# A change to a kernel

A Trainium2 kernel in raw Bass for eight cores. Each change is traced through the code before it is run; then its result is given, and at the end why.

## The inputs

The reference program's inputs, by name, type and shape, before any split over the cores:

~~~text
x: float32 [1, 1024, 128]
ctx_1024: float32 [1, 6404, 128]
g_xattn: float32 [2]
g_ffn: float32 [2]
L0_xattn_Wq: float32 [128, 128]
L0_xattn_Wk: float32 [128, 128]
L0_xattn_Wv: float32 [128, 128]
L0_xattn_gru_wih: float32 [384, 128]
L0_xattn_gru_whh: float32 [384, 128]
L0_xattn_gru_bih: float32 [384]
L0_xattn_gru_bhh: float32 [384]
L0_xattn_slot_norm_w: float32 [128]
L0_xattn_input_norm_w: float32 [128]
L0_ffn_centroids: float32 [64, 128]
L0_ffn_expert_biases: float32 [64]
L0_ffn_Ws_up: float32 [128, 64]
L0_ffn_Ws_down: float32 [64, 128]
L0_ffn_W_up: float32 [64, 128, 64]
L0_ffn_W_down: float32 [64, 64, 128]
L1_xattn_Wq: float32 [128, 1024]
L1_xattn_Wkv: float32 [128, 2048]
L1_xattn_Wo: float32 [1024, 128]
L1_xattn_ln_g: float32 [128]
L1_xattn_ln_b: float32 [128]
L1_ffn_w_router: float32 [128, 8]
L1_ffn_w_gating: float32 [128, 8]
L1_ffn_w_gate: float32 [8, 128, 512]
L1_ffn_w_up: float32 [8, 128, 512]
L1_ffn_w_down: float32 [8, 512, 128]
~~~

## The kernel

This version passes the check below. Parts that the changes do not touch are left out, as marked.

~~~python
import math
import concourse.bass as bass
from concourse import mybir
from contextlib import ExitStack
FP32 = mybir.dt.float32
BF16 = mybir.dt.bfloat16
FP16 = mybir.dt.float16
ALU = mybir.AluOpType
ACT = mybir.ActivationFunctionType
AX = mybir.AxisListType
NCORES = 8
P = 128
D = 128
T = 1024
TT = T // P
TO = T // NCORES
M = 6404
FULL = M // P
TAIL = M - FULL * P
UT = -(-M // P)
# ... lines 21 to 23 left out
INNER = HEADS * DH
# ... lines 25 to 28 left out
VAL_SCALE = float(2 ** 20)
SLOT_EPS = 1e-6
# ... lines 31 to 33 left out
CPE = F1 // P
CH1 = E1 * CPE
assert TO == P and T == INNER and CPE == GT
C_WIN, C_WSLOT, C_BIR, C_BIZ, C_BIN, C_BHR, C_BHZ, C_BHN, C_LNG, C_LNB = range(10)
def top(ap):
    return ap.bitcast(BF16).rearrange("p (n b) -> p b n", b=2)[:, 1, :]
def half(h):
    return slice(512 * h, 512 * h + 512)
def tile(i):
    return slice(P * i, P * i + P)
def keep_awake(k, pe, bank, n):
    for _ in range(n):
        pe.matmul(k.ps[:, bank, :], k.zero_h[:, 0:P], k.zero_h[:, :], start=True, stop=True)
class Chain:
    def __init__(self, eng, sem, base=0):
        self.eng, self.sem, self.n = eng, sem, base
    def __call__(self, ins):
        self.n = self.n + 1
        ins.then_inc(self.sem, 1)
        self.eng.wait_ge(self.sem, self.n)
class Core:
# ... lines 55 to 58 left out
    def sem(self, name):
        return self.ctx.enter_context(self.nc.semaphore(name))
def build(nc, a, out):
    with ExitStack() as stack:
        k = Core(nc, stack)
        k.x = k.sb("x_rows", [P, TT, D])
        k.cols = k.sb("cols_sb", [P, 10])
# ... lines 66 to 77 left out
        k.zbias_neg = k.sb("gru_z_bias_less", [P, 1])
# ... lines 79 to 82 left out
        k.n_t = k.sb("ctx_ln_t", [P, UT, 2, P], FP16)
# ... lines 84 to 87 left out
        k.norm_sems = [k.sem(f"own_norm_{n}") for n in ("root", "row", "turned", "ready", "dve")]
        k.ps = stack.enter_context(nc.psum_tensor("ps", [P, 8, 512], FP32))
        k.ld_x, k.ld_small, k.ld_slot_w, k.ld_w0, k.ld_join = (k.sem(f"ld_{n}") for n in ("x", "small", "slot_w", "w0", "join"))
        with ExitStack() as l0:
            k.slots = k.sb("slots_t", [P, T], FP32, l0)
# ... lines 93 to 96 left out
            k.pth = k.sb("ctx_rms_t_hi", [P, UT * P], FP16, l0)
            k.ptl = k.sb("ctx_rms_t_lo", [P, UT * P], FP16, l0)
# ... lines 99 to 103 left out
            with ExitStack() as at:
                slot_attention(k, at, q)
        with ExitStack() as rest:
            k.w1 = k.sb("ffn1_w", [P, CH1, 3 * P], FP32, rest)
            k.ld_w1 = k.sem("ld_w1")
# ... lines 109 to 115 left out
R = 4
class SlotQueries:
    def __init__(self, k, scope):
        self.k = k
        self.qh, self.ql = (k.sb(n, [P, T], FP16, scope) for n in ("slot_qh", "slot_ql"))
        self.e = k.sb("slot_exps", [P, R, T], FP32, scope)
        self.el = k.sb("slot_exps_lo", [P, R, T], FP16, scope)
        self.t = [self.e[:, n, :] for n in range(R)] + [
            self.el[:, n:n + 2, :].rearrange("p a n -> p (a n)").bitcast(FP32) for n in range(0, R, 2)]
        self.slots_ready, self.sq, self.q_ps, self.ss, self.log, self.root, self.scaled, self.high, self.low = (
            k.sem(f"sq_{n}") for n in ("slots", "sq", "q_ps", "ss", "log", "root", "scaled", "high", "low"))
    def products(self, pe, it, h, q_bank):
        pe.wait_ge(self.slots_ready, 2 * it + h + 1)
        pe.matmul(self.k.ps[:, q_bank, :], self.k.wqk[:, :], self.k.slots[:, half(h)], start=True, stop=True).then_inc(self.q_ps, 1)
    def mean_squares(self, pe, it, h, ss_bank):
        pe.wait_ge(self.sq, 2 * it + h - 1)
        pe.matmul(self.k.ps[:, ss_bank, :], self.k.mean_w[:, :], self.t[0][:, half(h)], start=True, stop=True).then_inc(self.ss, 1)
    def square(self, act, it, h):
        act.wait_ge(self.slots_ready, 2 * it + h + 1)
        act.activation(self.t[0][:, half(h)], self.k.slots[:, half(h)], ACT.Square).then_inc(self.sq, 1)
    def roots(self, act, it, ss_banks):
# ... lines 137 to 143 stand in the diff
        n = 2 * it + h - 1
        dve.wait_ge(self.root, n)
        dve.wait_ge(self.q_ps, n)
        dve.scalar_tensor_tensor(out=self.t[3][:, half(h)], in0=self.k.ps[:, q_bank, :], scalar=self.k.win_s[:, :],
                                 in1=self.t[2][:, half(h)], op0=ALU.mult, op1=ALU.mult).then_inc(self.scaled, 1)
    def highs(self, act, it):
        for h in range(2):
            act.wait_ge(self.scaled, 2 * it + h - 1)
            act.activation(self.qh[:, half(h)], self.t[3][:, half(h)], ACT.Copy).then_inc(self.high, 1)
    def lows(self, dve, it):
        for h in range(2):
            dve.wait_ge(self.high, 2 * it + h - 1)
            dve.tensor_tensor(self.ql[:, half(h)], self.t[3][:, half(h)], self.qh[:, half(h)], ALU.subtract).then_inc(self.low, 1)
def prologue(k, scope, a, q):
    nc, ps = k.nc, k.ps
# ... lines 159 to 162 left out
    x_st = k.sb("n0_stats", [P, TT, 6], FP32, scope)
    x_mv = k.sb("n0_mv", [P, TT, 2], FP32, scope)
    x_sc = k.sb("n0_scale", [P, 2, TT], FP32, scope)
    x_rt = k.sb("n0_root", [P, 2, TT], FP32, scope)
    x_ms = k.sb("n0_mean_squares", [P, TT], FP32, scope)
    x_rs = k.sb("n0_rms_scale", [P, 3, TT], FP32, scope)
# ... lines 169 to 177 left out
    xr = free[:, 5 * INNER:5 * INNER + TT * D].rearrange("p (i d) -> p i d", d=D)
    wvo_sum = k.sb("wvo_sum", [P, D], FP32, scope)
    bias_b = wqv_t[:, 0:TO]
    k.ld_ctx = [k.sem(f"ld_ctx{c}") for c in range(len(CHUNKS))]
    consts, ident_ready, x_stats, x_aggr, x_root, x_scaled, x_ready, x_turned, ms_ready, xr_scaled, xr_ready, xr_turned, xr_copied, q_ps, q_high, d_ch, p_ch = (
        k.sem(n) for n in ("consts", "ident", "x_stats", "x_aggr", "x_root", "x_scaled", "x_ready", "x_turned", "ms_ready", "xr_scaled", "xr_ready", "xr_turned", "xr_copied",
                         "pro_q_ps", "pro_q_high", "pro_dve", "pro_pool"))
    w_turned, wt_ready, w_ps, w_copied = (k.sem(f"sw_{n}") for n in ("turned", "wt", "ps", "copied"))
    stats_done, aggr_done, mask_ready, msq_ready, roots_done, scaled, p_act, p_pool, p_turned, pth_done, ptl_done = (
        k.sem(f"c_{n}") for n in ("stats", "aggr", "mask", "msq", "roots", "scaled", "p_act", "p_pool", "turned", "pth", "ptl"))
    win_ready = k.sem("win_ready")
    vo_ps, vo_done, qk_ps, qk_done, sum_ps, sum_done, bias_ready = (
        k.sem(f"join_{n}") for n in ("vo_ps", "vo", "qk_ps", "qk", "sum_ps", "sum", "bias"))
    groups = [[(g, min(g + GT, hi)) for g in range(lo, hi, GT)] for lo, hi in CHUNKS]
    flat = [g for chunk in groups for g in chunk]
    first = [sum(len(g) for g in groups[:c]) for c in range(len(CHUNKS) + 1)]
    NB = 4
    X_BANK, WT_BANK, W_BANK, XR_BANK, Q_BANK, SUM_BANK = 4, 6, 7, 6, 4, 6
    JOIN = {"vo": (6, 6), "qk": (4, 4)}
    small = ((k.cols, "cols"), (k.gates, "gates"), (k.cent, "cent_t"), (k.bias_e, "bias_e"), (k.rout, "rout_w"))
    LASTC = len(CHUNKS) - 1
    def joined(which, r):
        return [(odd, slice(DH * odd, DH * odd + DH), JOIN[which][r] + odd) for odd in range(2)]
# ... lines 201 to 204 left out
    with nc.Block() as block:
        @block.sync
        def _(sp):
            sp.dma_start(k.x[:, :, :], a["x"].rearrange("(i p) d -> p i d", p=P)).then_inc(k.ld_x, 16)
            body = a["ctx"][0, 0:FULL * P, :].rearrange("(p j) d -> p j d", j=FULL)
            for c, (lo, hi) in enumerate(CHUNKS):
# ... lines 211 to 221 left out
        def _(pool):
# ... lines 223 to 230 left out
            for c, (lo, hi) in enumerate(CHUNKS):
# ... lines 232 to 235 left out
                if c == 0:
                    pool.wait_ge(xr_scaled, 1)
                    for i in range(TT):
                        pool.tensor_scalar(xr[:, i, :], k.x[:, i, :], x_rs[:, 1, i:i + 1], x_rs[:, 2, i:i + 1],
                                           ALU.mult, ALU.add).then_inc(xr_ready, 1)
        @block.vector
        def _(dve):
# ... lines 243 to 246 left out
            dve.memset(k.eps6[:, :], SLOT_EPS).then_inc(consts, 1)
# ... lines 248 to 265 left out
            def stats(c):
# ... lines 267 to 276 left out
                dve.scalar_tensor_tensor(out=msq[:, 0, lo:hi], in0=msq[:, 0, lo:hi], scalar=1e-6, in1=mv[:, lo:hi, 1],
                                         op0=ALU.add, op1=ALU.add).then_inc(msq_ready, 1)
                dve.memset(k.rows[:, lo:hi, D], VAL_SCALE)
            def scales(c):
# ... lines 281 to 286 left out
                dve.tensor_scalar(rms_v[:, lo:hi], recips[:, 0, lo:hi], VAL_SCALE, None, ALU.mult).then_inc(scaled, 1)
# ... lines 288 to 290 left out
                ins = dve.tensor_scalar(k.lnm[:, lo:hi], k.lnm[:, lo:hi], -1.0, 1.0, ALU.mult, ALU.add)
# ... lines 292 to 295 left out
            def lows(c):
                for n in range(first[c], first[c + 1]):
                    lo, hi = flat[n]
                    at = slice(lo * P, hi * P)
                    dve.wait_ge(pth_done, n + 1)
                    dve.scalar_tensor_tensor(out=k.ptl[:, at], in0=ps[:, n % NB, 0:(hi - lo) * P], scalar=1.0 / VAL_SCALE,
                                             in1=k.pth[:, at], op0=ALU.mult, op1=ALU.subtract).then_inc(ptl_done, 1)
# ... lines 303 to 311 left out
            dve.tensor_scalar(k.win_s[:, :], k.cols[:, C_WIN:C_WIN + 1], SLOT_SCALE, None, ALU.mult).then_inc(win_ready, 1)
# ... lines 313 to 321 left out
            for h in range(2):
                dve.wait_ge(q_high, h + 1)
                dve.scalar_tensor_tensor(out=q.ql[:, half(h)], in0=ps[:, Q_BANK + h, :], scalar=k.win_s[:, :],
                                         in1=q.qh[:, half(h)], op0=ALU.mult, op1=ALU.subtract).then_inc(q.low, 1)
# ... lines 326 to 328 left out
        def _(pe):
            def turn(c):
                for n in range(first[c], first[c + 1]):
# ... lines 332 to 338 left out
                    for j in range(lo, hi):
                        ins = pe.transpose(ps[:, n % NB, tile(j - lo)], k.rows[:, j, 0:D], k.ident[:, :])
                    ins.then_inc(p_turned, 1)
            def join(which, lhs, rhs, r, done):
                for s in range(INNER // P // 2):
                    c = r * (INNER // P // 2) + s
                    for odd, at, b in joined(which, r):
                        ins = pe.matmul(ps[:, b, tile(s)], lhs[at, c, :], rhs[at, c, :], start=True, stop=True)
                ins.then_inc(done, 1)
            pe.wait_ge(ident_ready, 1)
            for h in range(2):
                for i in range(4 * h, 4 * h + 4):
                    pe.wait_ge(x_ready, i + 1)
                    ins = pe.transpose(ps[:, X_BANK + h, tile(i - 4 * h)], xn[:, i, :], k.ident[:, :])
                ins.then_inc(x_turned, 1)
# ... lines 354 to 362 left out
            for h in range(2):
                for i in range(4 * h, 4 * h + 4):
                    pe.wait_ge(xr_ready, i + 1)
                    ins = pe.transpose(ps[:, XR_BANK + h, tile(i - 4 * h)], xr[:, i, :], k.ident[:, :])
                ins.then_inc(xr_turned, 1)
            turn(1)
            pe.wait_ge(q.slots_ready, 2)
            for h in range(2):
                pe.wait_ge(xr_copied, h + 1)
                pe.matmul(ps[:, Q_BANK + h, :], k.wqk[:, :], q.t[0][:, half(h)], start=True, stop=True).then_inc(q_ps, 1)
# ... lines 373 to 377 left out
            pe.wait_ge(q.low, 2)
# ... lines 379 to 381 left out
            for c in range(INNER // P):
                ins = pe.matmul(ps[:, SUM_BANK, 0:D], wv_t[:, c, :], wo[:, c, :], start=c == 0, stop=c == INNER // P - 1)
            ins.then_inc(sum_ps, 1)
# ... lines 385 to 390 left out
        def _(act):
            act.preload_act_table(ACT.Sqrt)
            act.wait_ge(consts, 1)
            act.wait_ge(x_aggr, TT)
            act.activation(x_rt[:, 0, :], x_mv[:, :, 1], ACT.Sqrt, bias=k.eps5[:, :]).then_inc(x_root, 1)
            act.wait_ge(x_scaled, 1)
            for i in range(TT):
                act.activation(xn[:, i, :], k.x[:, i, :], ACT.Identity, bias=x_sc[:, 1, i:i + 1],
                               scale=x_sc[:, 0, i:i + 1]).then_inc(x_ready, 1)
            act.wait_ge(ms_ready, 1)
            act.activation(x_rt[:, 1, :], x_ms[:, :], ACT.Sqrt, bias=k.eps6[:, :]).then_inc(x_root, 1)
# ... lines 402 to 405 left out
            def rows(c):
                lo, hi = CHUNKS[c]
                act.wait_ge(scaled, c + 1)
                for j in range(lo, hi):
                    if not on_pool(j):
                        act.activation(k.rows[:, j, 0:D], k.rows[:, j, 0:D], ACT.Copy, scale=rms_v[:, j:j + 1]).then_inc(p_act, 1)
            def highs(c):
                for n in range(first[c], first[c + 1]):
                    lo, hi = flat[n]
                    act.wait_ge(p_turned, n + 1)
                    act.activation(k.pth[:, lo * P:hi * P], ps[:, n % NB, 0:(hi - lo) * P], ACT.Copy,
                                   scale=1.0 / VAL_SCALE).then_inc(pth_done, 1)
            def copy_joined(which, m, r, done, copied, **scale):
                act.wait_ge(done, r + 1)
                for odd, _, b in joined(which, r):
                    act.activation(heads_of(m, r, odd), ps[:, b, :].rearrange("p (s d) -> p s d", d=D), ACT.Copy,
                                   **scale).then_inc(copied, 1)
# ... lines 423 to 427 left out
            for h in range(2):
                act.wait_ge(x_turned, h + 1)
                act.activation(k.slots[:, half(h)], ps[:, X_BANK + h, :], ACT.Copy).then_inc(q.slots_ready, 1)
# ... lines 431 to 434 left out
            act.activation(k.wqk[:, :], ps[:, W_BANK, 0:D], ACT.Copy, scale=k.cols[:, C_WSLOT:C_WSLOT + 1]).then_inc(w_copied, 1)
# ... lines 436 to 438 left out
            act.activation(k.wvi[:, :], ps[:, W_BANK, 0:3 * D], ACT.Copy, scale=k.cols[:, C_WIN:C_WIN + 1]).then_inc(w_copied, 1)
            highs(0)
            for h in range(2):
                act.wait_ge(xr_turned, h + 1)
                act.activation(q.t[0][:, half(h)], ps[:, XR_BANK + h, :], ACT.Copy).then_inc(xr_copied, 1)
# ... lines 444 to 447 left out
            for h in range(2):
                act.wait_ge(q_ps, h + 1)
                act.activation(q.qh[:, half(h)], ps[:, Q_BANK + h, :], ACT.Copy, scale=k.win_s[:, :]).then_inc(q_high, 1)
            copy_joined("vo", k.wvo, 0, vo_ps, vo_done, scale=k.cols[:, C_LNG:C_LNG + 1])
# ... lines 452 to 454 left out
            act.preload_act_table(ACT.Exp)
            copy_joined("vo", k.wvo, 1, vo_ps, vo_done, scale=k.cols[:, C_LNG:C_LNG + 1])
# ... lines 457 to 460 left out
            copy_sum(1, k.o_const)
def slot_attention(k, scope, sq):
    nc, ps, slots = k.nc, k.ps, k.slots
    wvi = k.wvi
    whh = [k.slot_w[:, D * (6 + n):D * (7 + n)] for n in range(3)]
    qh, ql, e, el, t, slots_ready = sq.qh, sq.ql, sq.e, sq.el, sq.t, sq.slots_ready
    LEAD = 3
    CUT, LAST_CUT = 192, 608
    def cut(j):
        return CUT if j < UT - 2 else LAST_CUT
    mx, nb, sums, rec = (k.sb(f"slot_{n}", [P, R, 1], FP32, scope) for n in ("mx", "nb", "sums", "rec"))
    vh, vl = (k.sb(n, [P, R, D + 1], FP16, scope) for n in ("slot_vh", "slot_vl"))
    v32 = k.sb("slot_v32", [P, D + 1], FP32, scope)
    den = k.sb("slot_den", [P, 2, TT], FP32, scope)
# ... lines 475 to 481 stand in the diff
    u_dve, u_act, ut_ps, ut_sb, r_ps, z_ps, n_ps, r_ready, z_ready, zh_ready, rh_ready, n_ready, g_dve, own_turned = (
# ... lines 483 to 489 stand in the diff
    LN_COUNT = (23, 23, UT - 46)
    LN_TILES = [{(8 if it == LAST else 2) * n: sum(LN_COUNT[:it]) + n for n in range(LN_COUNT[it])} for it in range(NITER)]
    def own_only(it):
        return it == LAST
    def tiles(it):
        return range(1 if own_only(it) else TT)
    def halves(it):
# ... lines 497 to 504 stand in the diff
        return (0, 2, 6) if own_only(it) else (0, 2)
    def pair(it, j):
        return score_banks(it)[j % len(score_banks(it))]
    def ln_tile(it, j):
        return LN_TILES[it].get(j)
    def ln_bank(it):
        return 5 if own_only(it) else 7
    with nc.Block() as block:
        @block.tensor
        def _(pe):
            for it in range(NITER):
                n0, own = it * UT, own_only(it)
                if it:
                    sq.products(pe, it, 0, 2)
                    for h in range(2):
                        sq.mean_squares(pe, it, h, h)
                    sq.products(pe, it, 1, 3)
                def scores(j):
# ... lines 523 to 536 stand in the diff
                        if i == 0:
                            pe.wait_ge(vh_ready, n0 + j + 1)
                        pe.matmul(acc[i], top(e[:, q, tile(i)]), vh[:, q, :], start=False, stop=False, skip_group_check=True)
                    for i in tiles(it):
                        if i == 0:
                            pe.wait_ge(vl_ready, n0 + j + 1)
                        pe.matmul(acc[i], top(e[:, q, tile(i)]), vl[:, q, :], start=False, stop=False, skip_group_check=True)
                    for i in tiles(it):
                        if i == 0 and own:
                            pe.wait_ge(el_dve if j % 2 else el_pool, j // 2 + 1)
                        elif i == 0:
                            pe.wait_ge(el_ready, n0 + j + 1)
                        ins = pe.matmul(acc[i], el[:, q, tile(i)], vh[:, q, :], start=False, stop=False, skip_group_check=True)
                    ins.then_inc(pv_done, 1)
                def turn_ln(n):
# ... lines 552 to 554 left out
                    if n >= 1:
                        pe.wait_ge(nt_done, n)
                    pe.matmul(ps[:, ln_bank(it), 0:P], k.n_rows[:, n, 0, :], k.ident_h[:, :], start=True, stop=True)
                    pe.matmul(ps[:, ln_bank(it), P:2 * P], k.n_rows[:, n, 1, :], k.ident_h[:, :], start=True, stop=True).then_inc(nt_ps, 1)
                for n in [i % (1 if own else 3) for i in range(AWAKE if it else 3)]:
                    pe.matmul(ps[:, ACC + n, :], k.zero_h[:, 0:P], k.zero_h[:, :], start=True, stop=False, skip_group_check=True)
                width = halves(it)[0].stop
                def gate(bank, n, h, of_slots, first, stop):
                    lhs, rhs = (whh[n], slots) if of_slots else (wvi[:, n * D:n * D + D], t[4])
                    return pe.matmul(ps[:, bank + h, 0:width], lhs, rhs[:, halves(it)[h]], start=first, stop=stop)
                def early_gates(j):
                    if j in GATES_BESIDE:
                        bank, n = GATES_BESIDE[j]
                        pe.wait_ge(exp_done, n0 + j + 1)
                        for h in range(len(halves(it))):
                            gate(bank, n, h, True, True, False)
                for j in range(LEAD):
                    scores(j)
                if own:
                    for j in range(UT + 1):
                        if j + LEAD < UT:
                            scores(j + LEAD)
                        if j >= 1:
                            early_gates(j - 1)
                            values(j - 1)
                        turn_ln(ln_tile(it, j - 3))
                        if j >= UT - AWAKE_LAST:
                            pe.wait_ge(nt_done, UT)
                            keep_awake(k, pe, ln_bank(it), 1 if j + LEAD < UT else 3 if j < UT else AWAKE_LAST)
# ... lines 584 to 611 stand in the diff
        def _(act):
# ... lines 613 to 619 stand in the diff
                    sq.highs(act, it)
                def turned_ln(n):
                    if n is None:
                        return
                    act.wait_ge(nt_ps, n + 1)
                    act.activation(k.n_t[:, n, :, :], ps[:, ln_bank(it), 0:2 * P].rearrange("p (a n) -> p a n", a=2),
                                   ACT.Copy).then_inc(nt_done, 1)
                def ln_high(n):
                    if n is not None:
                        act.activation(k.n_rows[:, n, 0, :], k.rows[:, n, 0:D], ACT.Identity, bias=k.lnm[:, n:n + 1],
                                       scale=k.lnr[:, n:n + 1]).then_inc(nh_ready, 1)
                def exps(j):
                    b = pair(it, j)
                    act.wait_ge(nb_ready, n0 + j + 1)
                    if j >= R:
                        act.wait_ge(pv_done, n0 + j - R + 1)
                    act.activation(e[:, j % R, :].rearrange("p (h n) -> p h n", h=2), ps[:, b:b + 2, :],
                                   ACT.Exp, bias=nb[:, j % R, :], accum_out=sums[:, j % R, :]).then_inc(exp_done, 1)
                def rows_high(j):
                    act.wait_ge(rec_ready, n0 + j + 1)
                    act.activation(vh[:, j % R, :], k.rows[:, j, :], ACT.Copy, scale=rec[:, j % R, :]).then_inc(vh_ready, 1)
                if own:
# ... lines 642 to 644 left out
                        if j >= 1:
                            rows_high(j - 1)
                        turned_ln(ln_tile(it, j - 6))
                        ln_high(ln_tile(it, j))
                else:
                    for j in range(UT):
                        exps(j)
                        rows_high(j)
                        turned_ln(ln_tile(it, j - 4))
                        ln_high(ln_tile(it, j))
                act.preload_act_table(ACT.Sigmoid)
                if it == 0:
                    act.activation(k.tg[:, :], k.gates[:, :], ACT.Tanh)
                r, z, hn_r, n_t, u_t, z_not = t
                g0, width = gates_before(it), halves(it)[0].stop
# ... lines 660 to 670 stand in the diff
                    act.activation(u_t[:, at], ps[:, GN + h, 0:width], ACT.Copy).then_inc(ut_sb, 1)
                for h, at in enumerate(halves(it)):
                    act.wait_ge(r_ps, g0 + h + 1)
                    act.activation(r[:, at], ps[:, GR + h, 0:width], ACT.Sigmoid, bias=k.bsum[:, 0:1]).then_inc(r_ready, 1)
                    if h:
# ... lines 676 to 682 stand in the diff
        def _(pool):
            for it in range(NITER):
                n0, own = it * UT, own_only(it)
                def ln_low(n):
                    if n is None:
                        return
                    if n >= 1:
                        pool.wait_ge(nl_ready, n)
                    pool.tensor_scalar(n32[:, :], k.rows[:, n, 0:D], k.lnr[:, n:n + 1], k.lnm[:, n:n + 1],
                                       ALU.mult, ALU.add).then_inc(n32_ready, 1)
                    pool.wait_ge(n32_ready, n + 1)
                    pool.wait_ge(nh_ready, n + 1)
                    pool.tensor_tensor(k.n_rows[:, n, 1, :], n32[:, :], k.n_rows[:, n, 0, :], ALU.subtract).then_inc(nl_ready, 1)
                for j in range(UT):
                    q = j % R
                    if own:
                        if j >= R:
                            pool.wait_ge(pv_done, n0 + j - R + 1)
                        if j % 2 == 0:
                            pool.wait_ge(exp_done, n0 + j + 1)
                            pool.tensor_tensor(el[:, q, 0:TO], e[:, q, 0:TO], top(e[:, q, 0:TO]), ALU.subtract).then_inc(el_pool, 1)
                        if j:
                            pool.wait_ge(vl_ready, n0 + j)
                        pool.wait_ge(rec_ready, n0 + j + 1)
                        pool.tensor_scalar(v32[:, :], k.rows[:, j, :], rec[:, q, :], None, ALU.mult).then_inc(v32_ready, 1)
                        pool.wait_ge(v32_ready, j + 1)
                        pool.wait_ge(vh_ready, n0 + j + 1)
                        pool.tensor_tensor(vl[:, q, :], v32[:, :], vh[:, q, :], ALU.subtract).then_inc(vl_ready, 1)
                        ln_low(ln_tile(it, j))
                        continue
                    pool.wait_ge(exp_done, n0 + j + 1)
                    if j >= R:
                        pool.wait_ge(pv_done, n0 + j - R + 1)
                    at = slice(cut(j), T)
                    pool.tensor_tensor(el[:, q, at], e[:, q, at], top(e[:, q, at]), ALU.subtract).then_inc(el_ready, 1)
# ... lines 718 to 724 stand in the diff
            for it in range(NITER):
                n0, own = it * UT, own_only(it)
                if it:
                    for h in range(2):
                        sq.scale(dve, it, h, 2 + h)
                    sq.lows(dve, it)
                def shift(j):
                    q, b = j % R, pair(it, j)
                    dve.wait_ge(s_ready, n0 + j + 1)
                    m_chain(dve.tensor_reduce(mx[:, q, :], ps[:, b:b + 2, :], AX.XY, ALU.max))
                    if j >= R:
                        dve.wait_ge(exp_done, n0 + j - R + 1)
                    dve.tensor_scalar(nb[:, q, :], mx[:, q, :], -1.0, LIFT, ALU.mult, ALU.add).then_inc(nb_ready, 1)
                def scaled(j):
                    q = j % R
                    dve.wait_ge(exp_done, n0 + j + 1)
                    if j >= R:
                        dve.wait_ge(pv_done, n0 + j - R + 1)
                    dve.reciprocal(rec[:, q, :], sums[:, q, :]).then_inc(rec_ready, 1)
                    if own:
                        if j % 2:
                            dve.tensor_tensor(el[:, q, 0:TO], e[:, q, 0:TO], top(e[:, q, 0:TO]), ALU.subtract).then_inc(el_dve, 1)
                        return
                    at = slice(0, cut(j))
                    dve.tensor_tensor(el[:, q, at], e[:, q, at], top(e[:, q, at]), ALU.subtract)
                    dve.wait_ge(rec_ready, n0 + j + 1)
                    dve.wait_ge(vh_ready, n0 + j + 1)
                    dve.scalar_tensor_tensor(out=vl[:, q, :], in0=k.rows[:, j, :], scalar=rec[:, q, :],
                                             in1=vh[:, q, :], op0=ALU.mult, op1=ALU.subtract).then_inc(vl_ready, 1)
                ahead = 2 if own else 1
                for j in range(ahead):
                    shift(j)
                for j in range(UT):
                    if own:
                        scaled(j)
                    if j + ahead < UT:
# ... lines 761 to 791 stand in the diff
class OwnNorm:
    CHAINED = 4
    def __init__(self, k, scope, use):
        self.k, self.use = k, use
        self.xn = k.sb(f"n{use}_rows", [P, D], FP32, scope)
        self.st = k.sb(f"n{use}_st", [P, 6], FP32, scope)
        self.mv = k.sb(f"n{use}_mv", [P, 2], FP32, scope)
        self.sc = k.sb(f"n{use}_sc", [P, 2], FP32, scope)
        self.root = k.sb(f"n{use}_root", [P, 1], FP32, scope)
        self.root_ready, self.row_ready, self.turned, self.ready, self.d_ch = k.norm_sems
    def vector(self, dve):
        chain, k, mv, sc = Chain(dve, self.d_ch, self.CHAINED * (self.use - 1)), self.k, self.mv, self.sc
        chain(dve.bn_stats(self.st[:, :], k.x[:, 0, :]))
        chain(dve.bn_aggr(mv[:, :], self.st[:, :]))
        dve.wait_ge(self.root_ready, self.use)
        chain(dve.reciprocal(sc[:, 0:1], self.root[:, :]))
        chain(dve.scalar_tensor_tensor(out=sc[:, 1:2], in0=mv[:, 0:1], scalar=-1.0, in1=sc[:, 0:1], op0=ALU.mult, op1=ALU.mult))
        dve.tensor_scalar(self.xn[:, :], k.x[:, 0, :], sc[:, 0:1], sc[:, 1:2], ALU.mult, ALU.add).then_inc(self.row_ready, 1)
    AWAKE = 9
    def tensor(self, pe, bank):
        keep_awake(self.k, pe, bank, self.AWAKE)
        pe.wait_ge(self.row_ready, self.use)
        pe.transpose(self.k.ps[:, bank, 0:TO], self.xn[:, :], self.k.ident[:, :]).then_inc(self.turned, 1)
    def scalar(self, act, bank, after=ACT.Exp):
        act.wait_ge(self.d_ch, self.CHAINED * (self.use - 1) + 2)
        act.activation(self.root[:, :], self.mv[:, 1:2], ACT.Sqrt, bias=self.k.eps5[:, :]).then_inc(self.root_ready, 1)
        act.preload_act_table(after)
        act.wait_ge(self.turned, self.use)
        act.activation(self.k.xo_t[:, :], self.k.ps[:, bank, 0:TO], ACT.Copy).then_inc(self.ready, 1)
class FirstExperts:
    UP, TURN, Y = 0, 4, 6
    AHEAD = 4
    def __init__(self, k, scope):
# ... lines 825 to 828 left out
        self.up_ready, self.in_ready, self.h_ready, self.turned, self.ht_ready, self.down_done, self.cw_ready = (
            k.sem(f"f0_{n}") for n in ("up", "in", "h", "turned", "ht", "down", "cw"))
    def cols(self, g):
        return slice(0, len(self.groups[g]) * P)
    def up(self, pe, g):
# ... lines 834 to 836 left out
        out = self.k.ps[:, self.UP + g % self.AHEAD, self.cols(g)].rearrange("p (c n) -> p c n", n=P)
        pe.matmul(out, self.k.xo_t[:, :], self.k.w0[:, cs[0]:cs[-1] + 1, 0:P], start=True, stop=True).then_inc(self.up_ready, 1)
    def turn(self, pe, g):
# ... lines 840 to 842 left out
        for s, _ in enumerate(self.groups[g]):
            ins = pe.transpose(self.k.ps[:, self.TURN + g % 2, tile(s)], self.h[:, g % 2, tile(s)], self.k.ident[:, :])
        ins.then_inc(self.turned, 1)
    def down(self, pe, g):
        pe.wait_ge(self.ht_ready, g + 1)
        for s, c in enumerate(self.groups[g]):
            ins = pe.matmul(self.k.ps[:, self.Y, 0:D], self.ht[:, g % 2, tile(s)], self.k.w0[:, c, P:2 * P],
                            start=c == 0, stop=c == CH0 - 1)
        ins.then_inc(self.down_done, 1)
# ... lines 852 to 862 left out
    def scalar(self, act):
        ps, n = self.k.ps, len(self.groups)
        def inner(g):
# ... lines 866 to 868 left out
            act.activation(self.inner[:, g % 2, self.cols(g)], ps[:, self.UP + g % self.AHEAD, self.cols(g)], ACT.Silu).then_inc(self.in_ready, 1)
        def turned(g):
# ... lines 871 to 873 left out
            act.activation(self.ht[:, g % 2, self.cols(g)], ps[:, self.TURN + g % 2, self.cols(g)], ACT.Copy).then_inc(self.ht_ready, 1)
# ... lines 875 to 879 left out
    def vector(self, dve):
        for g, cs in enumerate(self.groups):
# ... lines 882 to 889 left out
def first_ffn(k, scope, a):
    nc, ps = k.nc, k.ps
# ... lines 892 to 896 left out
    aff_ready, e_ready, zero, d_ch = (k.sem(f"top_{n}") for n in ("aff", "exp", "zero", "dve"))
    NORM_BANK, AFF_BANK = 6, 7
    aff = ps[:, AFF_BANK, 0:E0]
    with nc.Block() as block:
# ... lines 901 to 914 left out
        def _(act):
            norm.scalar(act, NORM_BANK, ACT.Silu)
            act.wait_ge(d_ch, 1)
            act.activation(sig[:, :], aff, ACT.Tanh, scale=0.5).then_inc(e_ready, 1)
# ... lines 919 to 939 left out
class SecondExperts:
    GATE, UP, Y = 0, 2, 4
    def __init__(self, k, scope):
# ... lines 943 to 945 left out
        self.up_ready, self.in_ready, self.h_ready, self.down_done, self.summed, self.cw_ready = (
            k.sem(f"f1_{n}") for n in ("up", "in", "h", "down", "summed", "cw"))
    def up(self, pe, e):
# ... lines 949 to 951 left out
        for m, bank in enumerate((self.GATE, self.UP)):
            for s in range(CPE):
                ins = pe.matmul(k.ps[:, bank + e % 2, tile(s)], k.w1[:, CPE * e + s, tile(m)], k.xo_t[:, :], start=True, stop=True)
            ins.then_inc(self.up_ready, 1)
    def down(self, pe, e):
# ... lines 957 to 960 left out
        for s in range(CPE):
            ins = pe.matmul(k.ps[:, self.Y + e % 2, 0:D], self.h[:, e % 2, tile(s)], k.w1[:, CPE * e + s, tile(2)],
                            start=s == 0, stop=s == CPE - 1)
        ins.then_inc(self.down_done, 1)
# ... lines 965 to 977 left out
    def vector(self, dve):
# ... lines 979 to 985 left out
        def summed(e):
# ... lines 987 to 991 left out
            return dve.scalar_tensor_tensor(out=k.x[:, 0, :], in0=k.ps[:, self.Y + e % 2, 0:D], scalar=self.cw[:, e:e + 1],
                                            in1=k.x[:, 0, :], op0=ALU.mult, op1=ALU.add).then_inc(self.summed, 1)
# ... lines 994 to 999 left out
    nc, ps = k.nc, k.ps
# ... lines 1001 to 1051 left out
def cross_attention(k, scope):
    nc, ps = k.nc, k.ps
# ... lines 1054 to 1062 left out
    qh, ql = (k.sb(n, [P, 2, 512], FP16, scope) for n in ("q_shifted_hi", "q_shifted_lo"))
    e = k.sb("x_exps", [P, R, 512], FP32, scope)
    el = k.sb("x_exps_lo", [P, R, 512], FP16, scope)
# ... lines 1066 to 1074 left out
    SUM_STEP, SUM_HEADS = 3, 2
    DVE_EVERY = 4
    AWAKE, AWAKE_SUMS, AWAKE_END = 5, 4, 9
    def width(n):
# ... lines 1079 to 1104 left out
    s_ready, exp_done, pool_low, dve_low, pv_done = (k.sem(f"x_{n}") for n in ("s", "exp", "pool_low", "dve_low", "pv"))
    side_ready, side_free, kz_ready, qh_ready, ql_ready, o_copied, o_done, y_ch, d_ch = (
        k.sem(f"x_{n}") for n in ("side_ready", "side_free", "kz", "qh", "ql", "o_copied", "o_done", "y", "dve"))
    NORM_BANK, Q_BANK = 7, 0
    with nc.Block() as block:
        @block.tensor
        def _(pe):
            norm.tensor(pe, NORM_BANK)
            pe.wait_ge(norm.ready, norm.use)
            def queries(n):
                for i, h in enumerate(HEAD_GROUPS[n]):
                    ins = pe.matmul(ps[:, Q_BANK + n, tile(i)], k.wqk_h[:, h, :], k.xo_t[:, :], start=True, stop=True)
                ins.then_inc(qk_ps, 1)
            queries(0)
            def side(use):
# ... lines 1120 to 1123 left out
                if kind == "max":
# ... lines 1125 to 1127 left out
                    ins = pe.matmul(o[:, 0:(hi - lo) * P].rearrange("p (t n) -> p t n", n=P), q, k.n_t[:, lo:hi, 0, :],
                                    start=True, stop=True)
                    if g == G - 1:
                        at = (hi - lo) * P
                        ins = pe.matmul(o[:, at:at + TAIL], q, k.n_t[:, FULL, 0, P - TAIL:P], start=True, stop=True)
                elif kind == "shift":
                    pe.wait_ge(kz_ready, n + 1)
                    for i, h in enumerate(HEAD_GROUPS[n]):
                        ins = pe.matmul(o[:, tile(i)], kz[:, h, :], k.ident_h[:, :], start=True, stop=True)
                else:
                    pe.wait_ge(o_copied, n + 1)
                    for i, h in enumerate(heads_of_sum(n, m)):
                        ins = pe.matmul(o[:, (D + 1) * i:(D + 1) * (i + 1)], o_sum[:, tile(SUM_HEADS * m + i)],
# ... lines 1141 to 1152 left out
            def values(u):
                n, j = divmod(u, UT)
                q, w = u % R, width(n)
                if j == 0 and n >= 2:
                    pe.wait_ge(o_copied, n - 1)
                o, eh = ps[:, ACC + n % 2, 0:w], top(e[:, q, 0:w])
                pe.wait_ge(exp_done, u + 1)
                pe.matmul(o, k.n_rows[:, j, 0, :], eh, start=j == 0, stop=False)
                pe.matmul(o, k.n_rows[:, j, 1, :], eh, start=False, stop=False)
                pe.wait_ge(dve_low if is_dve(u) else pool_low, lows_till(u))
                pe.matmul(o, k.n_rows[:, j, 0, :], el[:, q, 0:w], start=False, stop=j == UT - 1).then_inc(pv_done, 1)
# ... lines 1164 to 1185 left out
        def _(act):
# ... lines 1187 to 1191 left out
            def high(n):
# ... lines 1193 to 1223 left out
        def _(dve):
# ... lines 1225 to 1258 left out
            def low(n):
# ... lines 1260 to 1326 left out
~~~

## The check

Each version is built for the chip and then run in the instruction-level simulator with its race detector on. The run must end, and the outputs must be finite and agree with the reference within bounds. A version can fail by a data race, a semaphore race, a deadlock, NaN or inf, wrong values, a read of memory that it has not written, or a refusal by the build. The simulator fills memory that was never written with NaN and refuses most reads of bytes that still belong to an earlier tile. The race detector takes semaphore waits and drains, with what follows from them, as order. Queue order serves between TensorE's matmuls and transposes, except in the row-tile case below; on another engine it does not order a compute instruction's write after an earlier compute instruction's read, whatever the distance. It also counts as data races, when nothing orders them, two engines on one PSUM bank and 32-partition quadrant, reads included; two matmuls from different row tiles of one tiling mode into one bank and quadrant; and two Pool instructions in which different Q7 cores both read or both write the same 16 partitions, the cores being counted from each operand's start partition. A wait on an engine's compute instruction covers its earlier compute instructions. Most reads of SBUF or PSUM bytes last written under another tensor's name are refused, padding included.

## Change 1, to the kernel above

~~~diff
--- before.py
+++ after.py
@@ -137,7 +137,6 @@
         for h in range(2):
             act.wait_ge(self.ss, 2 * it + h - 1)
             act.activation(self.t[1][:, half(h)], self.k.ps[:, ss_banks[h], :], ACT.Ln, bias=self.k.eps6[:, :]).then_inc(self.log, 1)
-        for h in range(2):
             act.wait_ge(self.log, 2 * it + h - 1)
             act.activation(self.t[2][:, half(h)], self.t[1][:, half(h)], ACT.Exp, scale=-0.5).then_inc(self.root, 1)
     def scale(self, dve, it, h, q_bank):
@@ -475,7 +474,7 @@
     n32 = k.sb("ctx_ln_f32", [P, D], FP32, scope)
     s_ready, nb_ready, exp_done, el_ready, rec_ready, vh_ready, vl_ready, pv_done, m_dve, v32_ready = (
         k.sem(f"sm_{n}") for n in ("s", "nb", "exp", "el", "rec", "vh", "vl", "pv", "dve", "v32"))
-    den_ready = k.sem("sg_den")
+    den_ready, zn_ready, nz_ready, acc_done = (k.sem(f"sg_{n}") for n in ("den", "zn", "nz", "acc"))
     el_dve, el_pool = k.sem("sm_el_dve"), k.sem("sm_el_pool")
     n32_ready, nh_ready, nl_ready, nt_ps, nt_done = (
         k.sem(f"cn_{n}") for n in ("n32", "nh", "nl", "nt_ps", "nt_done"))
@@ -483,7 +482,7 @@
         k.sem(f"sg_{n}") for n in ("u_dve", "u_act", "ut_ps", "ut_sb", "r_ps", "z_ps", "n_ps", "r", "z", "zh", "rh", "n", "dve", "own_turned"))
     ACC = 4
     acc = [ps[:, ACC + i // 3, (D + 1) * (i % 3):(D + 1) * (i % 3) + D + 1] for i in range(TT)]
-    AWAKE, AWAKE_GATES, AWAKE_LAST = 18, 10, 5
+    AWAKE, AWAKE_GATES, AWAKE_LAST = 9, 10, 5
     GR, GZ, GN, GH = 0, 2, 4, 6
     GATES_BESIDE = {UT - 2: (GZ, 1), UT - 1: (GR, 0)}
     LAST = NITER - 1
@@ -497,8 +496,11 @@
         return [slice(0, TO)] if own_only(it) else [half(0), half(1)]
     def gates_before(it):
         return 2 * it
+    def dens_before(it):
+        return 3 * it
     def u_on_act(i):
-        return i // 3 == 1
+        return i % 2 == 1
+    LAST_OF_BANK = (2, 5, 7)
     def u_before(it, on_act):
         return it * sum(u_on_act(i) == on_act for i in range(TT))
     def score_banks(it):
@@ -523,14 +525,37 @@
                     held = len(score_banks(it))
                     if j >= held:
                         pe.wait_ge(exp_done, n0 + j - held + 1)
+                    if j == 0 and it:
+                        for h in range(2):
+                            pe.wait_ge(sq.high, 2 * it + h - 1)
+                            o = ps[:, pair(it, j) + h, :]
+                            pe.matmul(o, k.pth[:, tile(j)], qh[:, half(h)], start=True, stop=False)
+                            pe.matmul(o, k.ptl[:, tile(j)], qh[:, half(h)], start=False, stop=False)
+                        for h in range(2):
+                            pe.wait_ge(sq.low, 2 * it + h + 1)
+                            ins = pe.matmul(ps[:, pair(it, j) + h, :], k.pth[:, tile(j)], ql[:, half(h)], start=False, stop=True)
+                        ins.then_inc(s_ready, 1)
+                        return
                     for h in range(2):
                         if j == 0:
-                            pe.wait_ge(sq.low, it * 2 + h + 1)
+                            pe.wait_ge(sq.low, h + 1)
                         o = ps[:, pair(it, j) + h, :]
                         pe.matmul(o, k.pth[:, tile(j)], qh[:, half(h)], start=True, stop=False)
                         pe.matmul(o, k.pth[:, tile(j)], ql[:, half(h)], start=False, stop=False)
                         ins = pe.matmul(o, k.ptl[:, tile(j)], qh[:, half(h)], start=False, stop=True)
                     ins.then_inc(s_ready, 1)
+                def last_values():
+                    j, q = UT - 1, (UT - 1) % R
+                    pe.wait_ge(vh_ready, n0 + j + 1)
+                    pe.wait_ge(vl_ready, n0 + j + 1)
+                    pe.wait_ge(el_ready, n0 + j + 1)
+                    for i in range(TT):
+                        pe.matmul(acc[i], top(e[:, q, tile(i)]), vh[:, q, :], start=False, stop=False, skip_group_check=True)
+                        pe.matmul(acc[i], top(e[:, q, tile(i)]), vl[:, q, :], start=False, stop=False, skip_group_check=True)
+                        ins = pe.matmul(acc[i], el[:, q, tile(i)], vh[:, q, :], start=False, stop=False, skip_group_check=True)
+                        if i in LAST_OF_BANK:
+                            ins.then_inc(acc_done, 1)
+                    pe.sem_inc(pv_done, 1)
                 def values(j):
                     q = j % R
                     for i in tiles(it):
@@ -584,28 +609,36 @@
                 else:
                     for j in range(UT):
                         early_gates(j)
-                        values(j)
+                        if j == UT - 1:
+                            last_values()
+                        else:
+                            values(j)
                         if j + LEAD < UT:
                             scores(j + LEAD)
                         turn_ln(ln_tile(it, j - 1))
-                    pe.wait_ge(nt_done, sum(LN_COUNT[:it + 1]))
-                    gate(GH, 2, 1, True, True, True)
                 for i in tiles(it):
-                    by_act = sum(u_on_act(m) for m in range(max(i + 1, 3 if i < 4 else 6)))
-                    pe.wait_ge(u_dve, u_before(it, False) + (1 if own else max(i + 1, 3 if i < 4 else 6) - by_act))
-                    if by_act and not own:
+                    copied = 1 if own else max(i + 1, 3 if i < 4 else 6)
+                    by_act = 0 if own else sum(u_on_act(m) for m in range(copied))
+                    pe.wait_ge(u_dve, u_before(it, False) + copied - by_act)
+                    if by_act:
                         pe.wait_ge(u_act, u_before(it, True) + by_act)
                     ins = pe.transpose(ps[:, GN + i // 4, tile(i % 4)], t[3][:, tile(i)], k.ident[:, :])
                     if i % 4 == 3 or own:
                         ins.then_inc(ut_ps, 1)
-                gate(GH, 2, 0, True, True, True)
+                if own:
+                    gate(GH, 2, 0, True, True, True)
+                else:
+                    pe.wait_ge(nt_done, sum(LN_COUNT[:it + 1]))
+                    gate(GH, 2, 1, True, True, True)
                 for h in range(len(halves(it))):
                     pe.wait_ge(ut_sb, gates_before(it) + h + 1)
                     gate(GR, 0, h, False, False, True).then_inc(r_ps, 1)
+                    if h == 0 and not own:
+                        gate(GH, 2, 0, True, True, True)
                     gate(GZ, 1, h, False, False, True).then_inc(z_ps, 1)
                     gate(GN, 2, h, False, True, True).then_inc(n_ps, 1)
-                pe.wait_ge(r_ready, gates_before(it) + 1)
-                keep_awake(k, pe, GR, AWAKE_GATES)
+                pe.wait_ge(z_ready, gates_before(it) + 1)
+                keep_awake(k, pe, GZ, AWAKE_GATES)
             pe.wait_ge(slots_ready, 2 * NITER + 1)
             pe.transpose(ps[:, 0, 0:P], slots[:, 0:TO], k.ident[:, :]).then_inc(own_turned, 1)
         @block.scalar
@@ -613,7 +646,7 @@
             for it in range(NITER):
                 n0, own = it * UT, own_only(it)
                 if it:
-                    act.preload_act_table(ACT.Ln)
+                    act.preload_act_table_set("natural_log_exp_and_others")
                     for h in range(2):
                         sq.square(act, it, h)
                     sq.roots(act, it, (0, 1))
@@ -660,11 +693,11 @@
                 last = len(halves(it)) - 1
                 def new(h, at):
                     act.wait_ge(rh_ready, g0 + h + 1)
-                    act.activation(n_t[:, at], hn_r[:, at], ACT.Tanh, bias=k.cols[:, C_BIN:C_BIN + 1]).then_inc(n_ready, 1)
+                    act.activation(ps[:, GR + h, 0:width], hn_r[:, at], ACT.Tanh, bias=k.cols[:, C_BIN:C_BIN + 1]).then_inc(n_ready, 1)
                 if not own:
-                    act.wait_ge(den_ready, it + 1)
                     for i in tiles(it):
                         if u_on_act(i):
+                            act.wait_ge(den_ready, dens_before(it) + i // 3 + 1)
                             act.activation(n_t[:, tile(i)], acc[i][:, 0:D], ACT.Copy, scale=den[:, 1, i:i + 1]).then_inc(u_act, 1)
                 for h, at in enumerate(halves(it)):
                     act.wait_ge(ut_ps, g0 + h + 1)
@@ -676,7 +709,6 @@
                         new(h - 1, halves(it)[h - 1])
                     act.wait_ge(z_ps, g0 + h + 1)
                     act.activation(z[:, at], ps[:, GZ + h, 0:width], ACT.Sigmoid, bias=k.bsum[:, 1:2]).then_inc(z_ready, 1)
-                    act.activation(z_not[:, at], ps[:, GZ + h, 0:width], ACT.Sigmoid, bias=k.zbias_neg[:, :], scale=-1.0)
                 new(last, halves(it)[last])
             act.preload_act_table(ACT.Sqrt)
         @block.gpsimd
@@ -718,7 +750,8 @@
                     ln_low(ln_tile(it, j))
                 for h, at in enumerate(halves(it)):
                     pool.wait_ge(z_ready, gates_before(it) + h + 1)
-                    pool.tensor_tensor(t[1][:, at], t[1][:, at], slots[:, at], ALU.mult).then_inc(zh_ready, 1)
+                    pool.tensor_scalar(t[5][:, at], t[1][:, at], -1.0, 1.0, ALU.mult, ALU.add).then_inc(zn_ready, 1)
+                    pool.tensor_tensor(t[3][:, at], t[1][:, at], slots[:, at], ALU.mult).then_inc(zh_ready, 1)
         @block.vector
         def _(dve):
             m_chain, g_chain = Chain(dve, m_dve), Chain(dve, g_dve)
@@ -761,31 +794,46 @@
                         shift(j + ahead)
                     if not own:
                         scaled(j)
-                r, zh, hn_r, n_t, u_t, z_not = t
+                r, z, hn_r, zh, u_t, z_not = t
+                n_t = zh
                 g0, width = gates_before(it), halves(it)[0].stop
-                dve.wait_ge(pv_done, n0 + UT)
                 for n in range(1 if own else 3):
+                    if own:
+                        dve.wait_ge(pv_done, n0 + UT)
+                    else:
+                        dve.wait_ge(acc_done, 3 * it + n + 1)
                     m = min(3, len(tiles(it)) - 3 * n)
+                    of = slice(3 * n, 3 * n + m)
                     sums_n = ps[:, ACC + n, 0:m * (D + 1)].rearrange("p (i d) -> p i d", d=D + 1)[:, :, D]
-                    ins = dve.tensor_scalar(den[:, 0, 3 * n:3 * n + m], sums_n, SLOT_EPS * VAL_SCALE, None, ALU.add)
-                g_chain(ins)
-                dve.reciprocal(den[:, 1, 0:len(tiles(it))], den[:, 0, 0:len(tiles(it))]).then_inc(den_ready, 1)
-                dve.wait_ge(den_ready, it + 1)
-                for i in tiles(it):
-                    if own or not u_on_act(i):
-                        dve.tensor_scalar(n_t[:, tile(i)], acc[i][:, 0:D], den[:, 1, i:i + 1], None, ALU.mult).then_inc(u_dve, 1)
+                    g_chain(dve.tensor_scalar(den[:, 0, of], sums_n, SLOT_EPS * VAL_SCALE, None, ALU.add))
+                    dve.reciprocal(den[:, 1, of], den[:, 0, of]).then_inc(den_ready, 1)
+                    dve.wait_ge(den_ready, dens_before(it) + n + 1)
+                    for i in range(3 * n, 3 * n + m):
+                        if own or not u_on_act(i):
+                            dve.tensor_scalar(n_t[:, tile(i)], acc[i][:, 0:D], den[:, 1, i:i + 1], None, ALU.mult).then_inc(u_dve, 1)
+                def less_z(h):
+                    dve.wait_ge(n_ready, g0 + h + 1)
+                    dve.wait_ge(zn_ready, g0 + h + 1)
+                    n = ps[:, GR + h, 0:width]
+                    dve.tensor_tensor(n, n, z_not[:, halves(it)[h]], ALU.mult).then_inc(nz_ready, 1)
+                def new_slots(h):
+                    dve.wait_ge(nz_ready, g0 + h + 1)
+                    dve.wait_ge(zh_ready, g0 + h + 1)
+                    at = halves(it)[h]
+                    dve.tensor_tensor(slots[:, at], ps[:, GR + h, 0:width], zh[:, at], ALU.add).then_inc(slots_ready, 1)
                 for h, at in enumerate(halves(it)):
                     dve.wait_ge(r_ready, g0 + h + 1)
                     g_chain(dve.scalar_tensor_tensor(out=hn_r[:, at], in0=ps[:, GH + h, 0:width],
                                                      scalar=k.cols[:, C_BHN:C_BHN + 1], in1=r[:, at],
                                                      op0=ALU.add, op1=ALU.mult))
+                    if h:
+                        less_z(h - 1)
                     dve.wait_ge(n_ps, g0 + h + 1)
                     dve.tensor_tensor(hn_r[:, at], ps[:, GN + h, 0:width], hn_r[:, at], ALU.add).then_inc(rh_ready, 1)
-                for h, at in enumerate(halves(it)):
-                    dve.wait_ge(n_ready, g0 + h + 1)
-                    g_chain(dve.tensor_tensor(hn_r[:, at], n_t[:, at], z_not[:, at], ALU.mult))
-                    dve.wait_ge(zh_ready, g0 + h + 1)
-                    dve.tensor_tensor(slots[:, at], hn_r[:, at], zh[:, at], ALU.add).then_inc(slots_ready, 1)
+                    if h:
+                        new_slots(h - 1)
+                less_z(len(halves(it)) - 1)
+                new_slots(len(halves(it)) - 1)
             dve.wait_ge(own_turned, 1)
             dve.scalar_tensor_tensor(out=k.x[:, 0, :], in0=ps[:, 0, 0:P], scalar=k.tg[:, 0:1], in1=k.x[:, 0, :],
                                      op0=ALU.mult, op1=ALU.add)
~~~

### Trace

1. Hunks, in order.
- `roots`: one loop, so Ln then Exp for each half (t[1], t[2], sems log and root).
- Semaphores: `den_ready` is joined by `zn_ready`, `nz_ready`, `acc_done`.
- `AWAKE` goes from 18 to 9.
- `dens_before(it)` = 3·it is new; `u_on_act` changes from `i // 3 == 1` to `i % 2 == 1`; `LAST_OF_BANK` is new.
- `scores(0)` for it ≥ 1: the ql products come last, into the two banks of the pair.
- `last_values`: tile order, `acc_done` at tiles 2, 5, 7, then `pe.sem_inc(pv_done, 1)`.
- PE tail: copy counts, place of the two GH gates, keep-awake on GZ behind `z_ready`.
- ACT: table set preload; tanh output into bank GR+h; per-bank den waits; `z_not` sigmoid removed.
- Pool: `z_not` into t[5], z·slots into t[3].
- DVE: denominators per bank, `less_z`, `new_slots` working on GR+h.

2. `roots`, it = 1. Half 0 waits ss ≥ 1, Ln, log ≥ 1, Exp; half 1 waits ss ≥ 2, Ln, log ≥ 2, Exp. PE makes both ss increments without needing root, so nothing circular appears. The halves are disjoint columns. `self.log` still covers the Ln to Exp read.

3. `scores(0)`, it = 1. Highs give sq.high 1 and 2, and the waits are `2 * it + h - 1` = 1, 2. The prologue increments q.low twice, so the waits 3 and 4 match `lows`. For each bank the first product has start=True and the last is the ql product; the two banks are separate, so no has_written bit is cleared in between. Banks 0 and 1 held mean squares, whose Ln reads precede root, scaled and high. The order holds.

4. `last_values`: UT = 51, so j = 50, q = 2. acc tiles 0–2 lie in bank 4, 3–5 in bank 5, 6–7 in bank 6, so `LAST_OF_BANK = (2, 5, 7)` marks the right tiles. The DVE waits are 3·it+1, +2, +3; three increments per non-own pass agree. The own pass keeps `values(j)` and the wait on pv_done.

5. Does `pe.sem_inc(pv_done, 1)` mislead a waiter? The Trainium skill's PSUM page says a sequencer increment can fire while a matmul is in flight. The waits in the same pass reach at most n0+51−4 = n0+47, on ACT, Pool and DVE at j = 50. `last_values` has already waited vh_ready, vl_ready and el_ready ≥ n0+51, each produced after those waits. The next pass waits from n0'+1 upward, which needs an increment of its own matmuls. No waiter relies on it for completion.

6. Who writes t[3] early? Slot 3 was last read by values(47), before acc_done. DVE and ACT copies therefore do not touch slot 2, which `last_values` still reads. That overlap closes with the acc_done wait.

7. Copy split, it = 0. DVE for bank 4: wait acc_done ≥ 1, add into den, chain, reciprocal increments den_ready to 1, `dve.wait_ge(den_ready, dens_before(it) + n + 1)`, then `dve.tensor_scalar(n_t[:, tile(i)], acc[i][:, 0:D], ...)` for i = 0 and 2. Both read bank 4. ACT: i = 1 is now its tile, so it waits den_ready ≥ 1 and reads `acc[1][:, 0:D]`, also in bank 4, all 128 partitions. Is anything between ACT's read of acc[1] and DVE's reads of acc[0] and acc[2]? ACT's only wait is den_ready 1, which comes before the DVE copies. DVE never waits on u_act. So two engines read one bank and quadrant with no order.

8. The same for the other banks: bank 5 has tiles 3 and 5 on ACT and 4 on DVE; bank 6 has 7 on ACT and 6 on DVE. The old predicate gave ACT exactly tiles 3–5, all of bank 5, and left banks 4 and 6 to DVE, so the copies never shared a bank. The Trainium skill's PSUM page says ScalarE-read against VectorE-read on one bank × quadrant collides, even on disjoint columns. This is a real conflict.

9. There is a further one in bank 5: ACT may still be reading tile 3 when DVE reads tile 4, and only the u_dve and u_act waits on PE join those streams. Those hold back PE alone.

10. PE transposes. i = 0: copied = 3, by_act = 1, u_dve ≥ 2, u_act ≥ 1, so bank 4 is free before GN is written. i = 3: copied 4, 2 and 2. i = 4: copied 6, 3 and 3, bank 5 free. i = 7: 4 and 4. PE's own side is covered.

11. GH gates. Before, `gate(GH, 2, 0, True, True, True)` stood ahead of the GR gates. Now, non-own, the order is wait ut_sb, `gate(GR, 0, h, ...).then_inc(r_ps, 1)`, then `gate(GH, 2, 0, ...)` with no increment, then GZ with z_ps. ACT takes r_ps 1 and gives r_ready 1. DVE waits r_ready ≥ g0+1 and reads `ps[:, GH + h, 0:width]`, bank 6 at h = 0. The r_ps increment belongs to a matmul before the bank 6 write, so it does not cover that write. DVE's next wait, n_ps, comes after the read. What orders it? Nothing printed: a second race, between the PE write and the DVE read. Bank 7 (h = 1) is written before the GR gates and is covered. The own pass issues GH before GR and is covered too.

12. Tanh into GR+h. ACT read GR+h for r first; DVE waits n_ready, then zn_ready, and writes the same bank fp32, one PSUM input and one SBUF input, legal. `new_slots` waits nz_ready and zh_ready. Per pass the counts are 2, matching g0.

13. Pool writes t[3][:, at] after z_ready, thus after z_ps, and PE's transposes of t[3] come earlier on PE. t[5] aliases el slots 2 and 3, last read by `last_values`, also earlier. Both are ordered.

14. Keep-awake on GZ (bank 2) waits z_ready ≥ g0+1; ACT's z read of bank 2 is over and `z_not` no longer reads there. Circularity: DVE at h = 1 needs n_ready 1 from ACT, which does r(1) then new(0); rh_ready 1 was given at h = 0. Nothing waits in a ring.

15. Weighing. No deadlock appears, the counts agree and the operands are legal as far as printed; the table-set call is not judged from unseen builder code. Two kinds of unordered pairs stand. The one met first, at the end of pass 0, is ACT and DVE both reading accumulator bank 4 once den_ready reaches 1. The unguarded bank 6 read follows a little later in the same pass. The forecast is a data race, a PSUM bank conflict.

Verdict before the run: it fails with a data race (chance of passing: 3 in 100).

### Result

The version failed with a data race.

~~~text
PsumBankConflict: PSUM bank conflict (core 0): Activation READ(ps) and the earlier DVE READ(ps) both use PSUM bank 4, partitions 0-31, and nothing orders them: the earlier instruction is DVE instruction #450 and engine Activation is only synchronized with DVE instructions through #448.
Prior Instruction I-7855 : DVE TensorScalarPtr out=[dt.float32@slot_exps_set+3328:[[4096, 128], [1, 128]]] in=[dt.float32@ps_set+2306:[[4096, 128], [1, 128]], dt.float32@slot_den_set+10:[[16, 128], [1, 1]]] op0=AluOpType.mult reverse0=False op1=AluOpType.bypass reverse1=False apply_transpose=False is_tensor_scalar_addr=False is_scalar_tensor_tensor=False is_tensor_tensor_scan=False negate_second_output=False  update:S[sg_u_dve]++1
Current Instruction I-5592 : ACT Activation wait:S[sg_den]>=1 out=[dt.float32@slot_exps_set+3200:[[4096, 128], [1, 128]]] in=[dt.float32@ps_set+2177:[[4096, 128], [1, 128]], 0, dt.float32@slot_den_set+9:[[16, 128], [1, 1]], 0] func=ActivationFunctionType.Copy  update:S[sg_u_act]++1
~~~

## Trying a fix

Step 7 found this. ACT reads `ps` offset 2177, `acc[1]`; DVE #450 reads 2306, `acc[2]`, both in bank 4. ACT's `sg_den` ≥ 1 reaches only #448, the reciprocal. Whole-bank ownership cures steps 7–9. Step 11's GH slip is mended too.

~~~diff
--- before.py
+++ after.py
@@ -500,5 +500,5 @@
         return 3 * it
     def u_on_act(i):
-        return i % 2 == 1
+        return i // 3 == 1
     LAST_OF_BANK = (2, 5, 7)
     def u_before(it, on_act):
@@ -633,7 +633,7 @@
                 for h in range(len(halves(it))):
                     pe.wait_ge(ut_sb, gates_before(it) + h + 1)
-                    gate(GR, 0, h, False, False, True).then_inc(r_ps, 1)
                     if h == 0 and not own:
                         gate(GH, 2, 0, True, True, True)
+                    gate(GR, 0, h, False, False, True).then_inc(r_ps, 1)
                     gate(GZ, 1, h, False, False, True).then_inc(z_ps, 1)
                     gate(GN, 2, h, False, True, True).then_inc(n_ps, 1)
~~~

ACT copies only bank 5, DVE banks 4 and 6. PE's computed counts become five on `u_dve` and three on `u_act` per full pass, matching the copies. `r_ps` now follows the bank 6 write, so `r_ready` covers DVE's read. No wait is added, and no new ring appears. The remaining risk is a hidden fault in the new PSUM tanh path, the sequencer increment of `pv_done`, or left-out lines. Chance of passing: 85 in 100.

The patched version passed the check.

The run confirms the bank split as a cure. The GH move rode along: no run tested it alone, or the race it closes, and the patched version was not run on a chip. The alternating split is given up, and so is the half 0 `GR` product's place ahead of `GH`. An increment on the `GH` gate with a DVE wait for it would keep that place.

## Why change 1 failed

The deciding rule stands in the check's text and in the Trainium skill's PSUM page: two engines on one bank and quadrant conflict when nothing orders them, reads and disjoint columns included. Before the change `i // 3 == 1` made ownership of the copies follow the banks, and one `den_ready` increment came after all of DVE's denominator reads.

A chip would be harmed where the reads overlap: that page measured `PSUM_COLLISION` and wrong data for ScalarE-read against VectorE-read. This kernel on a chip: not run.

The trace in hindsight. Steps 7 and 8 decided it.

Step 9, "only the u_dve and u_act waits on PE join those streams": `den_ready` joins DVE to ACT too. At 2 it covers the copies of tiles 0 and 2, but not that of tile 4, so the bank 5 conflict stands.

Step 12, "Per pass the counts are 2": the own pass has one half, so its count is 1; it is the last pass, so g0 still fits.

Step 13, "last read by `last_values`": el slot 3 was last read by `values(47)`, and the own pass uses `values(50)`. The order holds.

Step 11's bank 6 race is sound from the code, though the message does not report it.

To carry over. When a change redistributes PSUM reads between ScalarE and VectorE, map each tile to its bank and check that the two engines share no bank × quadrant without a wait between them. When a matmul moves behind the one whose semaphore guarded its reader, check which increment now covers it.
